# Whole kernel, first version: on-chip bucket sort of edges by receiver block, then a chunked online-softmax graph attention layer with ELU, residual and layernorm, in hand-synchronised Bass

A Trainium2 kernel in raw Bass, reviewed for correctness before it was run.

## The reference

~~~python
import numpy as np
import jax
import jax.numpy as jnp
def _softmax(x, axis=-1):
    return jax.nn.softmax(x, axis=axis)
def _gelu(x):
    return jax.nn.gelu(x, approximate=True)
def _silu(x):
    return jax.nn.silu(x)
def _sigmoid(x):
    return jax.nn.sigmoid(x)
def _layernorm(x, axis=-1, eps=1e-05):
    m = jnp.mean(x, axis=axis, keepdims=True)
    v = jnp.var(x, axis=axis, keepdims=True)
    return (x - m) / jnp.sqrt(v + eps)
def _scatter_add(tgt, idx, src, axis=0):
    return tgt.at[idx].add(src)
def _segment_sum(src, seg, n):
    return jax.ops.segment_sum(src, seg, n)
kernel_name = 'mk_gnn_resnorm_d1_gnn_r8_8cd8c2'
def setup_inputs(seed: int=0):
    np.random.seed(seed)
    _w = jnp.asarray
    def _rec_inputs():
        import jax
        import jax.numpy as jnp
        _gk = jax.random.key(seed)
        x = -0.000202 + 1 * jax.random.normal(jax.random.fold_in(_gk, 1), (6250, 128), jnp.float32)
        _s = jax.random.randint(jax.random.fold_in(_gk, 2), (100000,), 0, 6250, jnp.int32)
        _d = jax.random.randint(jax.random.fold_in(_gk, 3), (100000,), 0, 6250, jnp.int32)
        _loop = jnp.arange(6250, dtype=jnp.int32)
        src = jnp.concatenate([_s, _d, _loop])
        dst = jnp.concatenate([_d, _s, _loop])
        _o = jnp.argsort(dst, stable=True)
        src = src[_o]
        dst = dst[_o]
        edge_attr_128 = -6.47781e-05 + 0.999943 * jax.random.normal(jax.random.fold_in(_gk, 11), (206250, 128), jnp.float32)
        return (x, src, dst, edge_attr_128)
    x, src, dst, edge_attr_128 = _rec_inputs()
    def _L0_gnn_setup():
        import jax, jax.numpy as jnp
        import numpy as np
        N_NODES = 6250
        N_EDGES = 200000
        F = 128
        UNITS = 128
        def leaky_relu2(x):
            return jnp.where(x > 0, x, 0.2 * x)
        def glorot(key, shape):
            lim = np.sqrt(6.0 / (shape[0] + shape[1]))
            return jax.random.uniform(key, shape, jnp.float32, -lim, lim)
        key = jax.random.key(seed)
        ks = jax.random.split(key, 8)
        node = jax.random.normal(ks[0], (N_NODES, F), jnp.float32)
        edge = jax.random.normal(ks[1], (N_EDGES, F), jnp.float32)
        edge_index = jax.random.randint(ks[2], (N_EDGES, 2), 0, N_NODES, jnp.int64)
        W_lin = glorot(ks[3], (F, UNITS))
        b_lin = jnp.zeros((UNITS,), jnp.float32)
        W_att = glorot(ks[4], (2 * F, UNITS))
        b_att = jnp.zeros((UNITS,), jnp.float32)
        w_alpha = glorot(ks[5], (UNITS, 1))
        return {'node': node, 'edge': edge, 'edge_index': edge_index, 'W_lin': W_lin, 'b_lin': b_lin, 'W_att': W_att, 'b_att': b_att, 'w_alpha': w_alpha}
    _L0_gnn_all = _L0_gnn_setup()
    _L0_gnn_in = {k: v for k, v in _L0_gnn_all.items() if k in ('W_lin', 'b_lin', 'W_att', 'b_att', 'w_alpha')}
    del _L0_gnn_all
    return {'x': x, 'src': src, 'dst': dst, 'edge_attr_128': edge_attr_128, 'L0_gnn_W_lin': _L0_gnn_in['W_lin'], 'L0_gnn_b_lin': _L0_gnn_in['b_lin'], 'L0_gnn_W_att': _L0_gnn_in['W_att'], 'L0_gnn_b_att': _L0_gnn_in['b_att'], 'L0_gnn_w_alpha': _L0_gnn_in['w_alpha']}
def reference(x, src, dst, edge_attr_128, L0_gnn_W_lin, L0_gnn_b_lin, L0_gnn_W_att, L0_gnn_b_att, L0_gnn_w_alpha):
    import jax
    import jax.numpy as jnp
    def _L0_gnn_ref(node, edge, edge_index, W_lin, b_lin, W_att, b_att, w_alpha):
        import jax, jax.numpy as jnp
        import numpy as np
        N_NODES = 6250
        N_EDGES = 200000
        F = 128
        UNITS = 128
        def leaky_relu2(x):
            return jnp.where(x > 0, x, 0.2 * x)
        def glorot(key, shape):
            lim = np.sqrt(6.0 / (shape[0] + shape[1]))
            return jax.random.uniform(key, shape, jnp.float32, -lim, lim)
        recv = edge_index[:, 0]
        send = edge_index[:, 1]
        n_in = node[recv]
        n_out = node[send]
        wn_out = n_out @ W_lin + b_lin
        e_ij = leaky_relu2(jnp.concatenate([n_in, n_out], axis=-1) @ W_att + b_att)
        a_ij = (e_ij @ w_alpha)[:, 0]
        seg_max = jax.ops.segment_max(a_ij, recv, num_segments=N_NODES)
        seg_max = jnp.where(jnp.isfinite(seg_max), seg_max, 0.0)
        a_exp = jnp.exp(a_ij - seg_max[recv])
        denom = jax.ops.segment_sum(a_exp, recv, num_segments=N_NODES)
        alpha = a_exp / jnp.maximum(denom[recv], 1e-12)
        n_i = jax.ops.segment_sum(alpha[:, None] * wn_out, recv, num_segments=N_NODES)
        return jax.nn.elu(n_i)
    edge_index_t = jnp.stack([src, dst], axis=1)
    x = _layernorm(x + _L0_gnn_ref(x, edge_attr_128, edge_index_t, L0_gnn_W_lin, L0_gnn_b_lin, L0_gnn_W_att, L0_gnn_b_att, L0_gnn_w_alpha), axis=-1)
    return x
_drawn_inputs = setup_inputs
def setup_inputs(seed=0):
    import zlib
    import numpy as np
    out = dict(_drawn_inputs(seed))
    spreads = {'L0_gnn_b_lin': (0.0, 0.1), 'L0_gnn_b_att': (0.0, 0.8)}
    factors = {}
    for name, (base, spread) in spreads.items():
        noise = np.random.default_rng([zlib.crc32(name.encode()), seed]).standard_normal(out[name].shape)
        drawn = base * np.exp(spread * noise) if base else spread * noise
        out[name] = jnp.asarray(drawn.astype(out[name].dtype))
    for name, factor in factors.items():
        out[name] = (out[name] * factor).astype(out[name].dtype)
    return out
~~~

## The kernel

A first version; none has passed the check yet.

The kernel projects every node to P, Q and V and keeps P on chip. It sorts the edges by receiver block through a counted, ranked scatter into DRAM. It then walks 452 chunks of 512 edges, gathers sender rows, and forms logits with one-hot matmuls. A running per-node maximum, denominator and weighted sum are kept per block, and ELU, the residual and layernorm finish in SBUF. The five engines run a software pipeline ordered only by explicit semaphores, with six gather slots and double or triple buffers for several of the other stages.

~~~python
from contextlib import ExitStack
import concourse.bass as bass
from concourse import mybir
F32 = mybir.dt.float32
BF16 = mybir.dt.bfloat16
I32 = mybir.dt.int32
U16 = mybir.dt.uint16
ALU = mybir.AluOpType
ACT = mybir.ActivationFunctionType
AX_X = mybir.AxisListType.X
P = 128
BIG = float(2.0 ** 100)
PAD = 255
CAP = 60.0
EPS = 1e-5
SLOPE = 0.2
def gnn_kernel(nc, x, src, dst, w_lin, b_lin, w_att, b_att, w_alpha, out):
    N, F = x.shape
    E = src.shape[0]
    NB = -(-N // P)
    TAIL = N - (NB - 1) * P
    T = -(-E // P)
    FULL = E // T
    REST = E - FULL * T
    C = 4
    CHUNK = C * P
    NCH = (P * T) // CHUNK + NB
    AHEAD = 2
    U = 6
    W = (NCH + U) * C
    R = 2 * F + 1
    HALF = 13
    PAIRS = T // (2 * HALF)
    assert F == P and PAIRS * 2 * HALF == T and NCH == 452
    SEGS = [4, 10, 24, 24]
    assert sum(SEGS) == PAIRS
    seg_cols = [2 * HALF * n for n in SEGS]
    seg_from = [sum(seg_cols[:i]) for i in range(len(SEGS))]
    SEGMAX = max(seg_cols)
    table = nc.dram_tensor("qv_table", [NB * P, 2 * F], F32, kind="Internal").ap()
    sorted_list = nc.dram_tensor("sorted_list", [P * W, 1], I32, kind="Internal").ap()
    blocks_dram = nc.dram_tensor("chunk_blocks", [1, 4 * P], I32, kind="Internal").ap()
    with ExitStack() as ctx:
        def sb(name, shape, dt):
            return ctx.enter_context(nc.sbuf_tensor(name, shape, dt))
        def psum(name, shape, dt):
            return ctx.enter_context(nc.psum_tensor(name, shape, dt))
        def sem(name):
            return ctx.enter_context(nc.semaphore(name))
        identf = sb("identf", [P, P], F32)
        identb = sb("identb", [P, P], BF16)
        big_ident = sb("big_ident", [P, P], BF16)
        before = sb("before", [P, P], F32)
        onesf = sb("onesf", [P, P], F32)
        lane_i = sb("lane_i", [P, P], I32)
        lane = sb("lane", [P, P], BF16)
        bucket_i = sb("bucket_i", [P, NB], I32)
        bucket = sb("bucket", [P, NB], F32)
        pick = sb("pick", [2 * C, C, P], BF16)
        ones_row = sb("ones_row", [1, CHUNK], BF16)
        neg_big = sb("neg_big", [1, P], BF16)
        x_sb = sb("x_sb", [P, NB, F], F32)
        w3 = sb("w3", [P, 3 * F], F32)
        bias3 = sb("bias3", [1, 3 * F], F32)
        w_row = sb("w_row", [P, F], F32)
        x_turn = sb("x_turn", [P, 2, F], F32)
        xT = sb("xT", [P, 2, P], F32)
        qv_out = sb("qv_out", [P, 2, 2 * F], F32)
        parts_mem = sb("parts_mem", [P, NB * 3 * F], BF16)
        sums = sb("sums", [P, NB, F + 1], F32)
        peak = sb("peak", [P, NB], F32)
        recv = sb("recv", [P, T], I32)
        send = sb("send", [P, T], I32)
        word = sb("word", [P, T], I32)
        block_of = sb("block_of", [P, T], BF16)
        place = sb("place", [P, T], F32)
        addr = sb("addr", [P, T], I32)
        match = sb("match", [P, SEGMAX], BF16)
        count = sb("count", [P, SEGMAX], F32)
        totals = sb("totals", [P, NB], F32)
        run = sb("run", [P, NB], F32)
        nb_f = sb("nb_f", [P, NB], F32)
        nb_i = sb("nb_i", [P, NB], I32)
        ends = sb("ends", [P, NB], F32)
        chunk_i = sb("chunk_i", [P, 4], I32)
        chunk_no = sb("chunk_no", [P, 4], F32)
        passed = sb("passed", [P, 4, NB], F32)
        blk_f = sb("blk_f", [P, 4], F32)
        blk_i = sb("blk_i", [P, 4], I32)
        staged = sb("staged", [P, 2, 2, HALF], I32)
        words = sb("words", [P, W], I32)
        senders = sb("senders", [P, W], I32)
        lanes = sb("lanes", [P, W], BF16)
        blocks = sb("blocks", [1, 4 * P], I32)
        index = sb("index", [P, U, C], I32)
        rows = sb("rows", [P, U, C, R], F32)
        onehot = sb("onehot", [P, U, C, P], BF16)
        onehotT = sb("onehotT", [P, 3, CHUNK], BF16)
        leaky = sb("leaky", [P, CHUNK], F32)
        sloped = sb("sloped", [P, 2, CHUNK], F32)
        waste = sb("waste", [P, C, F], F32)
        logit = sb("logit", [P, 2, C], F32)
        logit_parts = sb("logit_parts", [P, 2, 2 * C], BF16)
        logitT = sb("logitT", [2 * C, 2, P], BF16)
        chunk_max = sb("chunk_max", [P, 1], F32)
        new_max = sb("new_max", [P, 1], F32)
        peak_hi = sb("peak_hi", [P, 3], BF16)
        peak_lo = sb("peak_lo", [P, 3], BF16)
        rounded = sb("rounded", [P, 1], F32)
        growth = sb("growth", [P, 2], F32)
        shrink = sb("shrink", [P, 2], F32)
        below = sb("below", [P, C], F32)
        capped = sb("capped", [P, 2, C], F32)
        weight = sb("weight", [P, 2, C], F32)
        weighted = sb("weighted", [P, 2, C, P], F32)
        recip = sb("recip", [P, NB], F32)
        stats = sb("stats", [P, NB, 6], F32)
        moments = sb("moments", [P, NB, 2], F32)
        onehotT_ps = psum("onehotT_ps", [P, 2, 2 * CHUNK], BF16)
        hidden_ps = psum("hidden_ps", [P, 2, CHUNK], F32)
        masked_ps = psum("masked_ps", [P, CHUNK], F32)
        sums_ps = psum("sums_ps", [P, CHUNK], F32)
        logitT_ps = psum("logitT_ps", [2 * C, 2 * CHUNK], BF16)
        peak_ps = psum("peak_ps", [P, 4, P], F32)
        turn_ps = (masked_ps, sums_ps)
        p_parts = parts_mem[:].rearrange("p (b s f) -> p b s f", s=3, f=F)
        elu_work = parts_mem[:].bitcast(F32)[:, 0:NB * F].rearrange("p (b f) -> p b f", f=F)
        p_f32 = sums[:, :, 0:F]
        filled = sem("filled")
        consts = sem("consts")
        consts_v = sem("consts_v")
        edges_in = sem("edges_in")
        x_in = sem("x_in")
        weights_in = sem("weights_in")
        prepared = sem("prepared")
        counted = sem("counted")
        totals_ps = sem("totals_ps")
        based = sem("based")
        ranked = sem("ranked")
        addressed = sem("addressed")
        seg_ready = sem("seg_ready")
        padded = sem("padded")
        scatter_staged = sem("scatter_staged")
        scattered = [sem("scattered0"), sem("scattered1")]
        blk_ready = sem("blk_ready")
        blk_stored = sem("blk_stored")
        blk_loaded = sem("blk_loaded")
        x_staged = sem("x_staged")
        xT_ps = sem("xT_ps")
        xT_ready = sem("xT_ready")
        pqv_ps = sem("pqv_ps")
        p_ready = sem("p_ready")
        qv_ready = sem("qv_ready")
        qv_stored = [sem("qv_stored0"), sem("qv_stored1")]
        words_in = sem("words_in")
        unpacked = sem("unpacked")
        split = sem("split")
        indexed = sem("indexed")
        gathered = [sem(f"gathered{r}") for r in range(U)]
        onehot_ready = sem("onehot_ready")
        onehotT_done = sem("onehotT_done")
        onehotT_ready = sem("onehotT_ready")
        hidden_done = sem("hidden_done")
        sloped_ready = sem("sloped_ready")
        leaky_ready = sem("leaky_ready")
        logit_ready = sem("logit_ready")
        logit_hi_ready = sem("logit_hi_ready")
        logit_lo_ready = sem("logit_lo_ready")
        logitT_done = sem("logitT_done")
        logitT_ready = sem("logitT_ready")
        masked_done = sem("masked_done")
        chunk_max_ready = sem("chunk_max_ready")
        new_max_ready = sem("new_max_ready")
        peak_hi_ready = sem("peak_hi_ready")
        peak_lo_ready = sem("peak_lo_ready")
        rounded_ready = sem("rounded_ready")
        growth_ready = sem("growth_ready")
        peak_ready = sem("peak_ready")
        edge_peak_done = sem("edge_peak_done")
        below_ready = sem("below_ready")
        capped_ready = sem("capped_ready")
        weight_ready = sem("weight_ready")
        shrink_ready = sem("shrink_ready")
        weighted_ready = sem("weighted_ready")
        chunk_sums_done = sem("chunk_sums_done")
        sums_ready = sem("sums_ready")
        finish = sem("finish")
        exp_done = sem("exp_done")
        sqrt_done = sem("sqrt_done")
        normed = sem("normed")
        stored = sem("stored")
        BODIES = NCH // U
        PAIRS_X = NB // 2
        assert NB % 2 == 1
        def chunks(eng, step):
            for j in range(U):
                step(0, j)
            with eng.Fori(1, BODIES) as i:
                for j in range(U):
                    step(i, j)
            for j in range(NCH - BODIES * U):
                step(BODIES, j)
        def past(k, n):
            return not isinstance(k, int) or k >= n
        block = ctx.enter_context(nc.Block())
        @block.sync
        def _(sp):
            sp.wait_ge(filled, 4)
            for t, a in ((recv, src), (send, dst)):
                sp.dma_start(t[0:FULL, :], a[0:FULL * T].rearrange("(p c) -> p c", c=T)).then_inc(edges_in, 16)
                sp.dma_start(t[FULL:FULL + 1, 0:REST],
                             a[FULL * T:E].rearrange("(p c) -> p c", p=1)).then_inc(edges_in, 16)
            sp.dma_start(w3[:, 0:F], w_att[0:F, :]).then_inc(weights_in, 16)
            sp.dma_start(w3[:, F:2 * F], w_att[F:2 * F, :]).then_inc(weights_in, 16)
            sp.dma_start(w3[:, 2 * F:3 * F], w_lin).then_inc(weights_in, 16)
            sp.dma_start(bias3[0:1, 0:F], b_att.rearrange("(a d) -> a d", a=1)).then_inc(weights_in, 16)
            sp.dma_start(bias3[0:1, 2 * F:3 * F], b_lin.rearrange("(a d) -> a d", a=1)).then_inc(weights_in, 16)
            sp.dma_start(w_row[:], w_alpha.rearrange("d a -> a d").to_broadcast([P, F])).then_inc(weights_in, 16)
            sp.dma_start(x_sb[:, 0:NB - 1, :],
                         x[0:(NB - 1) * P, :].rearrange("(b p) f -> p b f", p=P)).then_inc(x_in, 16)
            sp.dma_start(x_sb[0:TAIL, NB - 1, :], x[(NB - 1) * P:N, :]).then_inc(x_in, 16)
            sp.wait_ge(filled, 5)
            sp.dma_start(sorted_list.rearrange("(p w) a -> p (w a)", w=W), words[:]).then_inc(padded, 16)
            def store_rows(b, j):
                sp.wait_ge(qv_ready, b + 1)
                sp.dma_start(table[bass.ds(b * P, P), :], qv_out[:, j, :]).then_inc(qv_stored[j], 16)
            with sp.Fori(0, PAIRS_X) as i:
                for j in (0, 1):
                    store_rows(i * 2 + j, j)
            store_rows(NB - 1, 0)
            sp.wait_ge(blk_ready, 1)
            sp.dma_start(blocks_dram.rearrange("a (p g) -> (a p) g", g=4), blk_i[:]).then_inc(blk_stored, 16)
            sp.wait_ge(blk_stored, 16)
            sp.dma_start(blocks[:], blocks_dram).then_inc(blk_loaded, 16)
            sp.wait_ge(scattered[0], 16 * HALF * PAIRS)
            sp.wait_ge(scattered[1], 16 * HALF * PAIRS)
            sp.dma_start(words[:], sorted_list.rearrange("(p w) a -> p (w a)", w=W)).then_inc(words_in, 16)
            sp.wait_ge(normed, NB)
            sp.dma_start(out[0:(NB - 1) * P, :].rearrange("(b p) f -> p b f", p=P),
                         x_sb[:, 0:NB - 1, :]).then_inc(stored, 16)
            sp.dma_start(out[(NB - 1) * P:N, :], x_sb[0:TAIL, NB - 1, :]).then_inc(stored, 16)
            sp.wait_ge(qv_stored[0], 16 * (PAIRS_X + 1))
            sp.wait_ge(qv_stored[1], 16 * PAIRS_X)
            sp.wait_ge(stored, 32)
        @block.gpsimd
        def _(pool):
            g = nc.gpsimd
            g.iota(lane_i[:], pattern=[[1, P]], base=0, channel_multiplier=0).then_inc(consts, 1)
            g.iota(bucket_i[:], pattern=[[1, NB]], base=0, channel_multiplier=0).then_inc(consts, 1)
            g.iota(chunk_i[:], pattern=[[1, 4]], base=0, channel_multiplier=4).then_inc(consts, 1)
            pool.wait_ge(filled, 10)
            for t, one in ((identf, 1.0), (identb, 1.0), (big_ident, BIG)):
                g.affine_select(out=t[:], in_=t[:], compare_op=ALU.not_equal, fill=one, base=0,
                                pattern=[[-1, P]], channel_multiplier=1).then_inc(consts, 1)
            g.affine_select(out=before[:], in_=before[:], compare_op=ALU.is_gt, fill=0.0, base=0,
                            pattern=[[1, P]], channel_multiplier=-1).then_inc(consts, 1)
            g.affine_select(out=pick[:], in_=pick[:], compare_op=ALU.not_equal, fill=1.0, base=0,
                            pattern=[[-1, C], [0, P]], channel_multiplier=1).then_inc(consts, 1)
            pool.wait_ge(consts, 8)
            g.affine_select(out=pick[:], in_=pick[:], compare_op=ALU.not_equal, fill=1.0, base=-C,
                            pattern=[[-1, C], [0, P]], channel_multiplier=1).then_inc(consts, 1)
            pool.wait_ge(padded, 16)
            with pool.Fori(0, PAIRS) as i:
                for h in (0, 1):
                    pool.wait_ge(scatter_staged, i * 2 + h + 1)
                    for c in range(HALF):
                        g.indirect_dma_start(
                            out=sorted_list, in_=staged[:, h, 1, c:c + 1], in_offset=None,
                            out_offset=bass.IndirectOffsetOnAxis(ap=staged[:, h, 0, c:c + 1], axis=0),
                        ).then_inc(scattered[h], 16)
            pool.wait_ge(qv_stored[0], 16 * (PAIRS_X + 1))
            pool.wait_ge(qv_stored[1], 16 * PAIRS_X)
            def gather(i, j):
                k = i * U + j
                pool.wait_ge(indexed, k + 1)
                if past(k, U):
                    pool.wait_ge(chunk_sums_done, k - U + 1)
                for c in range(C):
                    g.indirect_dma_start(
                        out=rows[:, j, c, 0:2 * F], out_offset=None, in_=table,
                        in_offset=bass.IndirectOffsetOnAxis(ap=index[:, j, c:c + 1], axis=0),
                    ).then_inc(gathered[j], 16)
            chunks(pool, gather)
            for k in range(NCH, NCH + AHEAD):
                gather(k // U, k % U)
        @block.scalar
        def _(act):
            a = nc.scalar
            act.wait_ge(x_in, 32)
            def stage_x(b, j):
                if past(b, 2):
                    act.wait_ge(xT_ps, b - 1)
                a.activation(x_turn[:, j, :], x_sb[:, bass.ds(b, 1), :].rearrange("p a f -> p (a f)"),
                             ACT.Copy).then_inc(x_staged, 1)
            def copy_xT(b, j):
                act.wait_ge(xT_ps, b + 1)
                a.activation(xT[:, j, :], turn_ps[j][:, 0:P], ACT.Copy).then_inc(xT_ready, 1)
            def copy_pqv(i, j):
                b = i * 2 + j
                act.wait_ge(pqv_ps, b + 1)
                a.activation(p_f32[:, bass.ds(b, 1), :].rearrange("p a f -> p (a f)"),
                             hidden_ps[:, j, 0:F], ACT.Copy).then_inc(p_ready, 1)
                if past(b, 2):
                    act.wait_ge(qv_stored[j], i * 16)
                a.activation(qv_out[:, j, :], hidden_ps[:, j, F:3 * F], ACT.Copy).then_inc(qv_ready, 1)
            def copy_pair(i):
                for j in (0, 1):
                    stage_x(i * 2 + j, j)
                for j in (0, 1):
                    copy_xT(i * 2 + j, j)
                for j in (0, 1):
                    copy_pqv(i, j)
            copy_pair(0)
            with act.Fori(1, PAIRS_X) as i:
                copy_pair(i)
            stage_x(NB - 1, 0)
            copy_xT(NB - 1, 0)
            copy_pqv(PAIRS_X, 0)
            def stage(i, h):
                if past(i, 1):
                    act.wait_ge(scattered[h], i * (16 * HALF))
                at = (i * 2 + h) * HALF
                a.activation(staged[:, h, 0, :], addr[:, bass.ds(at, HALF)], ACT.Copy)
                a.activation(staged[:, h, 1, :], word[:, bass.ds(at, HALF)], ACT.Copy).then_inc(scatter_staged, 1)
            done = 0
            for s, n in enumerate(SEGS):
                act.wait_ge(seg_ready, s + 1)
                if s == 0:
                    for h in (0, 1):
                        stage(0, h)
                with act.Fori(max(done, 1), done + n) as i:
                    for h in (0, 1):
                        stage(i, h)
                done += n
            def stage_index(k, r, rounds):
                if past(k, U):
                    act.wait_ge(gathered[r], rounds * (16 * C))
                a.activation(index[:, r, :], senders[:, bass.ds(k * C, C)], ACT.Copy).then_inc(indexed, 1)
            def copy_onehotT(k, j):
                act.wait_ge(onehotT_done, k + 1)
                if past(k, 3):
                    act.wait_ge(edge_peak_done, k - 2)
                a.activation(onehotT[:, j % 3, :], onehotT_ps[:, j % 2, 0:CHUNK], ACT.Copy).then_inc(onehotT_ready, 1)
            def slope(k, j):
                act.wait_ge(hidden_done, k + 1)
                if past(k, 2):
                    act.wait_ge(leaky_ready, k - 1)
                a.activation(sloped[:, j % 2, :], hidden_ps[:, j % 2, :], ACT.Copy, scale=SLOPE).then_inc(sloped_ready, 1)
            def copy_logitT(k, j):
                act.wait_ge(logitT_done, k + 1)
                if past(k, 2):
                    act.wait_ge(masked_done, k - 1)
                a.activation(logitT[:, j % 2, :], logitT_ps[:, 0:P], ACT.Copy).then_inc(logitT_ready, 1)
            def exponentials(k, j):
                act.wait_ge(growth_ready, k + 1)
                if past(k, 2):
                    act.wait_ge(sums_ready, k - 1)
                a.activation(shrink[:, j % 2:j % 2 + 1], growth[:, j % 2:j % 2 + 1], ACT.Exp).then_inc(shrink_ready, 1)
                act.wait_ge(capped_ready, k + 1)
                if past(k, 2):
                    act.wait_ge(weighted_ready, k - 1)
                a.activation(weight[:, j % 2, :], capped[:, j % 2, :], ACT.Exp).then_inc(weight_ready, 1)
            act.wait_ge(unpacked, 3)
            for k in range(U - 1):
                stage_index(k, k, 0)
            copy_onehotT(0, 0)
            copy_onehotT(1, 1)
            slope(0, 0)
            slope(1, 1)
            copy_logitT(0, 0)
            def step(i, j):
                k = i * U + j
                exponentials(k, j)
                copy_onehotT(k + 2, j + 2)
                slope(k + 2, j + 2)
                copy_logitT(k + 1, j + 1)
                stage_index(k + U - 1, (j + U - 1) % U, i + (j >= 1))
            chunks(act, step)
            act.wait_ge(finish, 4)
            a.activation(elu_work, elu_work, ACT.Exp).then_inc(exp_done, 1)
            act.wait_ge(finish, 9)
            a.activation(recip[:], recip[:], ACT.Sqrt).then_inc(sqrt_done, 1)
        @block.tensor
        def _(pe):
            t = nc.tensor
            pe.wait_ge(consts, 9)
            pe.wait_ge(filled, 15)
            pe.wait_ge(counted, NB)
            t.matmul(peak_ps[:, 0, 0:NB], before[:], totals[:], start=True, stop=True)
            t.matmul(peak_ps[:, 1, 0:NB], onesf[:], totals[:], start=True, stop=True).then_inc(totals_ps, 1)
            pe.wait_ge(weights_in, 6 * 16)
            def turn_x(b, j):
                if past(b, 2):
                    pe.wait_ge(xT_ready, b - 1)
                pe.wait_ge(x_staged, b + 1)
                t.transpose(turn_ps[j][:, 0:P], x_turn[:, j, :], identf[:]).then_inc(xT_ps, 1)
            def project(b, j):
                pe.wait_ge(xT_ready, b + 1)
                if past(b, 2):
                    pe.wait_ge(qv_ready, b - 1)
                t.matmul(hidden_ps[:, j, 0:3 * F], xT[:, j, :], w3[:], start=True, stop=False)
                t.matmul(hidden_ps[:, j, 0:3 * F], onesf[0:1, :], bias3[:], start=False, stop=True).then_inc(pqv_ps, 1)
            def pair(i):
                for j in (0, 1):
                    turn_x(i * 2 + j, j)
                for j in (0, 1):
                    project(i * 2 + j, j)
            pair(0)
            with pe.Fori(1, PAIRS_X) as i:
                pair(i)
            turn_x(NB - 1, 0)
            project(NB - 1, 0)
            def turn_onehot(k, j):
                pe.wait_ge(onehot_ready, k + 1)
                if past(k, 2):
                    pe.wait_ge(onehotT_ready, k - 1)
                for c in range(C):
                    mm = t.transpose(onehotT_ps[:, j % 2, c * P:(c + 1) * P], onehot[:, j % U, c, :], identb[:])
                mm.then_inc(onehotT_done, 1)
            def turn_logit(k, j):
                pe.wait_ge(logit_lo_ready, k + 1)
                if past(k, 1):
                    pe.wait_ge(logitT_ready, k)
                t.transpose(logitT_ps[:, 0:P], logit_parts[:, j % 2, :], identb[:]).then_inc(logitT_done, 1)
            def hidden(k, j, rounds):
                b = pe.value_load(blocks[0:1, bass.ds(k, 1)], min_val=0, max_val=NB - 1)
                pe.wait_ge(onehotT_ready, k + 1)
                pe.wait_ge(gathered[j % U], rounds * (16 * C))
                if past(k, 2):
                    pe.wait_ge(leaky_ready, k - 1)
                for c in range(C):
                    here = hidden_ps[:, j % 2, c * P:(c + 1) * P]
                    for s in range(3):
                        t.matmul(here, onehotT[:, j % 3, c * P:(c + 1) * P],
                                 p_parts[:, bass.ds(b, 1), s, :].rearrange("p a f -> p (a f)"),
                                 start=(s == 0), stop=False)
                    mm = t.matmul(here, identf[:], rows[:, j % U, c, 0:F], start=False, stop=True)
                mm.then_inc(hidden_done, 1)
            def mask(k, j):
                pe.wait_ge(logitT_ready, k + 1)
                if past(k, 1):
                    pe.wait_ge(chunk_max_ready, k)
                whole = masked_ps[:]
                t.matmul(whole, neg_big[:], ones_row[:], start=True, stop=False, skip_group_check=True)
                t.matmul(whole, big_ident[:], onehotT[:, j % 3, :], start=False, stop=False, skip_group_check=True)
                for c in range(C):
                    mm = t.matmul(whole[:, c * P:(c + 1) * P], pick[:, c, :], logitT[:, j % 2, :],
                                  start=False, stop=(c == C - 1), skip_group_check=True)
                mm.then_inc(masked_done, 1)
            def edge_peak(k, j):
                pe.wait_ge(peak_lo_ready, k + 1)
                if past(k, 1):
                    pe.wait_ge(below_ready, k)
                for c in range(C):
                    here = peak_ps[:, 0, c:c + 1]
                    lhs = onehotT[:, j % 3, c * P:(c + 1) * P]
                    t.matmul(here, lhs, peak_hi[:, j % 3:j % 3 + 1], start=True, stop=False)
                    mm = t.matmul(here, lhs, peak_lo[:, j % 3:j % 3 + 1], start=False, stop=True)
                mm.then_inc(edge_peak_done, 1)
            def chunk_sums(k, j):
                pe.wait_ge(weighted_ready, k + 1)
                if past(k, 1):
                    pe.wait_ge(sums_ready, k)
                for c in range(C):
                    mm = t.matmul(sums_ps[:, 0:F + 1], weighted[:, j % 2, c, :], rows[:, j % U, c, F:R],
                                  start=(c == 0), stop=(c == C - 1))
                mm.then_inc(chunk_sums_done, 1)
            pe.wait_ge(blk_loaded, 16)
            pe.wait_ge(split, 6)
            for k in (0, 1):
                turn_onehot(k, k)
            for k in (0, 1):
                hidden(k, k, 1)
            turn_logit(0, 0)
            mask(0, 0)
            edge_peak(0, 0)
            def step(i, j):
                k = i * U + j
                turn_onehot(k + 2, j + 2)
                turn_logit(k + 1, j + 1)
                hidden(k + 2, j + 2, i + 1 + (j + 2) // U)
                mask(k + 1, j + 1)
                chunk_sums(k, j)
                edge_peak(k + 1, j + 1)
            chunks(pe, step)
        @block.vector
        def _(dve):
            v = nc.vector
            v.memset(recv[:, REST:], NB * P - 1).then_inc(filled, 1)
            v.memset(send[:, REST:], 0).then_inc(filled, 1)
            v.memset(x_sb[:, NB - 1, :], 0.0).then_inc(filled, 1)
            v.memset(bias3[:], 0.0).then_inc(filled, 1)
            v.memset(words[:], PAD).then_inc(filled, 1)
            v.memset(identf[:], 0.0).then_inc(filled, 1)
            v.memset(identb[:], 0.0).then_inc(filled, 1)
            v.memset(big_ident[:], 0.0).then_inc(filled, 1)
            v.memset(before[:], 1.0).then_inc(filled, 1)
            v.memset(pick[:], 0.0).then_inc(filled, 1)
            v.memset(onesf[:], 1.0).then_inc(filled, 1)
            v.memset(ones_row[:], 1.0).then_inc(filled, 1)
            v.memset(neg_big[:], -BIG).then_inc(filled, 1)
            v.memset(peak[:], -BIG).then_inc(filled, 1)
            v.memset(rows[:, :, :, 2 * F:R], 1.0).then_inc(filled, 1)
            dve.wait_ge(consts, 3)
            v.tensor_copy(lane[:], lane_i[:]).then_inc(consts_v, 1)
            v.tensor_copy(bucket[:], bucket_i[:]).then_inc(consts_v, 1)
            v.tensor_copy(chunk_no[:], chunk_i[:]).then_inc(consts_v, 1)
            dve.wait_ge(edges_in, 64)
            v.tensor_scalar(addr[:], recv[:], 7, None, ALU.arith_shift_right).then_inc(prepared, 1)
            dve.wait_ge(prepared, 1)
            v.tensor_scalar(recv[:], recv[:], P - 1, None, ALU.bitwise_and).then_inc(prepared, 1)
            v.tensor_copy(block_of[:], addr[:]).then_inc(prepared, 1)
            dve.wait_ge(prepared, 3)
            v.scalar_tensor_tensor(out=word[:], in0=send[:], scalar=256.0, in1=recv[:],
                                   op0=ALU.mult, op1=ALU.add).then_inc(prepared, 1)
            dve.wait_ge(consts_v, 3)
            with dve.Fori(0, NB) as b:
                dve.wait_ge(counted, b)
                v.tensor_scalar(place[:], block_of[:], bucket[:, bass.ds(b, 1)], None, ALU.is_equal,
                                ALU.add, accum_out=totals[:, bass.ds(b, 1)]).then_inc(counted, 1)
            dve.wait_ge(totals_ps, 1)
            v.tensor_scalar(nb_i[:], peak_ps[:, 1, 0:NB], float(CHUNK - 1), None, ALU.add).then_inc(based, 1)
            dve.wait_ge(based, 1)
            v.tensor_scalar(nb_i[:], nb_i[:], CHUNK.bit_length() - 1, None, ALU.arith_shift_right).then_inc(based, 1)
            dve.wait_ge(based, 2)
            v.tensor_copy(nb_f[:], nb_i[:]).then_inc(based, 1)
            dve.wait_ge(based, 3)
            v.tensor_tensor_scan(ends[:], nb_f[:], nb_f[:], 0.0, ALU.add, ALU.max).then_inc(based, 1)
            dve.wait_ge(based, 4)
            v.tensor_tensor(run[:], ends[:], nb_f[:], ALU.subtract).then_inc(based, 1)
            dve.wait_ge(based, 5)
            v.scalar_tensor_tensor(out=run[:], in0=run[:], scalar=float(CHUNK), in1=peak_ps[:, 0, 0:NB],
                                   op0=ALU.mult, op1=ALU.add).then_inc(based, 1)
            v.tensor_tensor(passed[:], ends[:].unsqueeze(1).to_broadcast([P, 4, NB]),
                            chunk_no[:].unsqueeze(2).to_broadcast([P, 4, NB]), ALU.is_le).then_inc(based, 1)
            dve.wait_ge(based, 7)
            v.tensor_reduce(blk_f[:], passed[:], AX_X, ALU.add).then_inc(based, 1)
            dve.wait_ge(based, 8)
            v.tensor_scalar(blk_i[:], blk_f[:], float(NB - 1), None, ALU.min).then_inc(blk_ready, 1)
            for s, (at, n) in enumerate(zip(seg_from, seg_cols)):
                with dve.Fori(0, NB) as b:
                    base = (b + s * NB) * 4
                    dve.wait_ge(ranked, base)
                    v.tensor_scalar(match[:, 0:n], block_of[:, at:at + n], bucket[:, bass.ds(b, 1)], None,
                                    ALU.is_equal).then_inc(ranked, 1)
                    dve.wait_ge(ranked, base + 1)
                    v.tensor_tensor_scan(count[:, 0:n], match[:, 0:n], match[:, 0:n], run[:, bass.ds(b, 1)],
                                         ALU.add, ALU.max).then_inc(ranked, 1)
                    dve.wait_ge(ranked, base + 2)
                    v.copy_predicated(place[:, at:at + n], match[:, 0:n].bitcast(U16), count[:, 0:n]).then_inc(ranked, 1)
                    v.tensor_copy(run[:, bass.ds(b, 1)], count[:, n - 1:n]).then_inc(ranked, 1)
                dve.wait_ge(ranked, (s + 1) * NB * 4)
                cols = slice(at, at + n)
                v.tensor_scalar(recv[:, cols], place[:, cols], -1.0, None, ALU.add).then_inc(addressed, 1)
                dve.wait_ge(addressed, 3 * s + 1)
                v.tensor_scalar(send[:, cols], recv[:, cols], P - 1, None, ALU.bitwise_and).then_inc(addressed, 1)
                dve.wait_ge(addressed, 3 * s + 2)
                v.tensor_scalar(recv[:, cols], recv[:, cols], 7, None, ALU.arith_shift_right).then_inc(addressed, 1)
                dve.wait_ge(addressed, 3 * s + 3)
                v.scalar_tensor_tensor(out=addr[:, cols], in0=send[:, cols], scalar=float(W), in1=recv[:, cols],
                                       op0=ALU.mult, op1=ALU.add).then_inc(seg_ready, 1)
            dve.wait_ge(p_ready, NB)
            for s in range(3):
                v.tensor_copy(p_parts[:, :, s, :], p_f32).then_inc(split, 1)
                dve.wait_ge(split, 2 * s + 1)
                if s < 2:
                    v.tensor_tensor(p_f32, p_f32, p_parts[:, :, s, :], ALU.subtract).then_inc(split, 1)
                    dve.wait_ge(split, 2 * s + 2)
            v.memset(sums[:], 0.0).then_inc(split, 1)
            dve.wait_ge(words_in, 16)
            v.tensor_scalar(senders[:], words[:], 8, None, ALU.arith_shift_right).then_inc(unpacked, 1)
            dve.wait_ge(unpacked, 1)
            v.tensor_scalar(words[:], words[:], 255, None, ALU.bitwise_and).then_inc(unpacked, 1)
            dve.wait_ge(unpacked, 2)
            v.tensor_copy(lanes[:], words[:]).then_inc(unpacked, 1)
            dve.wait_ge(unpacked, 3)
            dve.wait_ge(weights_in, 6 * 16)
            dve.wait_ge(blk_loaded, 16)
            def make_onehot(k, j):
                v.tensor_tensor(onehot[:, j % U], lane[:].unsqueeze(1).to_broadcast([P, C, P]),
                                lanes[:, bass.ds(k * C, C)].unsqueeze(2).to_broadcast([P, C, P]),
                                ALU.is_equal).then_inc(onehot_ready, 1)
            def logits(k, j):
                if past(k, 1):
                    dve.wait_ge(logit_ready, k)
                dve.wait_ge(sloped_ready, k + 1)
                v.tensor_tensor(leaky[:], hidden_ps[:, j % 2, :], sloped[:, j % 2, :], ALU.max).then_inc(leaky_ready, 1)
                dve.wait_ge(leaky_ready, k + 1)
                for c in range(C):
                    dot = v.tensor_tensor_reduce(waste[:, c, :], leaky[:, c * P:(c + 1) * P], w_row[:], 1.0, 0.0,
                                                 ALU.mult, ALU.add, logit[:, j % 2, c:c + 1])
                dot.then_inc(logit_ready, 1)
            def split_logits(k, j):
                dve.wait_ge(logit_ready, k + 1)
                if past(k, 2):
                    dve.wait_ge(logitT_done, k - 1)
                parts = logit_parts[:, j % 2, :]
                v.tensor_copy(parts[:, 0:C], logit[:, j % 2, :]).then_inc(logit_hi_ready, 1)
                dve.wait_ge(logit_hi_ready, k + 1)
                v.tensor_tensor(parts[:, C:2 * C], logit[:, j % 2, :], parts[:, 0:C],
                                ALU.subtract).then_inc(logit_lo_ready, 1)
            def raise_peak(k, j, b):
                dve.wait_ge(masked_done, k + 1)
                v.tensor_reduce(chunk_max[:], masked_ps[:], AX_X, ALU.max).then_inc(chunk_max_ready, 1)
                dve.wait_ge(chunk_max_ready, k + 1)
                if past(k, 1):
                    dve.wait_ge(peak_ready, k)
                at = peak[:, bass.ds(b, 1)]
                v.tensor_tensor(new_max[:], chunk_max[:], at, ALU.max).then_inc(new_max_ready, 1)
                hi, lo = peak_hi[:, j % 3:j % 3 + 1], peak_lo[:, j % 3:j % 3 + 1]
                dve.wait_ge(new_max_ready, k + 1)
                v.tensor_copy(hi, new_max[:]).then_inc(peak_hi_ready, 1)
                dve.wait_ge(peak_hi_ready, k + 1)
                v.tensor_tensor(lo, new_max[:], hi, ALU.subtract).then_inc(peak_lo_ready, 1)
                dve.wait_ge(peak_lo_ready, k + 1)
                v.tensor_tensor(rounded[:], hi, lo, ALU.add).then_inc(rounded_ready, 1)
                dve.wait_ge(rounded_ready, k + 1)
                if past(k, 2):
                    dve.wait_ge(shrink_ready, k - 1)
                v.tensor_tensor(growth[:, j % 2:j % 2 + 1], at, rounded[:], ALU.subtract).then_inc(growth_ready, 1)
                dve.wait_ge(growth_ready, k + 1)
                v.tensor_tensor(at, hi, lo, ALU.add).then_inc(peak_ready, 1)
            def exponent(k, j):
                dve.wait_ge(edge_peak_done, k + 1)
                v.tensor_tensor(below[:], logit[:, j % 2, :], peak_ps[:, 0, 0:C], ALU.subtract).then_inc(below_ready, 1)
                dve.wait_ge(below_ready, k + 1)
                if past(k, 2):
                    dve.wait_ge(weight_ready, k - 1)
                v.tensor_scalar(capped[:, j % 2, :], below[:], CAP, None, ALU.min).then_inc(capped_ready, 1)
            def weigh(k, j):
                dve.wait_ge(weight_ready, k + 1)
                if past(k, 2):
                    dve.wait_ge(chunk_sums_done, k - 1)
                v.tensor_tensor(weighted[:, j % 2], onehot[:, j % U],
                                weight[:, j % 2, :].unsqueeze(2).to_broadcast([P, C, P]),
                                ALU.mult).then_inc(weighted_ready, 1)
            def add_sums(k, j, b):
                dve.wait_ge(chunk_sums_done, k + 1)
                dve.wait_ge(shrink_ready, k + 1)
                if past(k, 1):
                    dve.wait_ge(sums_ready, k)
                at = sums[:, bass.ds(b, 1), :].rearrange("p a f -> p (a f)")
                v.scalar_tensor_tensor(out=at, in0=at, scalar=shrink[:, j % 2:j % 2 + 1], in1=sums_ps[:, 0:F + 1],
                                       op0=ALU.mult, op1=ALU.add).then_inc(sums_ready, 1)
            def block_at(k):
                return dve.value_load(blocks[0:1, bass.ds(k, 1)], min_val=0, max_val=NB - 1)
            for k in range(3):
                make_onehot(k, k)
            logits(0, 0)
            split_logits(0, 0)
            raise_peak(0, 0, block_at(0))
            def step(i, j):
                k = i * U + j
                b, following = block_at(k), block_at(k + 1)
                exponent(k, j)
                logits(k + 1, j + 1)
                split_logits(k + 1, j + 1)
                weigh(k, j)
                make_onehot(k + 3, j + 3)
                raise_peak(k + 1, j + 1, following)
                add_sums(k, j, b)
            chunks(dve, step)
            dve.wait_ge(sums_ready, NCH)
            v.tensor_scalar(recip[:], sums[:, :, F], 1e-12, None, ALU.max).then_inc(finish, 1)
            dve.wait_ge(finish, 1)
            v.reciprocal(recip[:], recip[:]).then_inc(finish, 1)
            dve.wait_ge(finish, 2)
            n = sums[:, :, 0:F]
            v.tensor_tensor(n, n, recip[:].unsqueeze(2).to_broadcast([P, NB, F]), ALU.mult).then_inc(finish, 1)
            dve.wait_ge(finish, 3)
            v.tensor_scalar(elu_work, n, 0.0, None, ALU.min).then_inc(finish, 1)
            v.scalar_tensor_tensor(out=x_sb[:], in0=n, scalar=0.0, in1=x_sb[:], op0=ALU.max, op1=ALU.add).then_inc(finish, 1)
            dve.wait_ge(finish, 5)
            dve.wait_ge(exp_done, 1)
            v.scalar_tensor_tensor(out=x_sb[:], in0=elu_work, scalar=-1.0, in1=x_sb[:], op0=ALU.add, op1=ALU.add).then_inc(finish, 1)
            dve.wait_ge(finish, 6)
            for b in range(NB):
                last = v.bn_stats(stats[:, b, :], x_sb[:, b, :])
            last.then_inc(finish, 1)
            dve.wait_ge(finish, 7)
            for b in range(NB):
                last = v.bn_aggr(moments[:, b, :], stats[:, b, :])
            last.then_inc(finish, 1)
            dve.wait_ge(finish, 8)
            v.tensor_scalar(recip[:], moments[:, :, 1], EPS, None, ALU.add).then_inc(finish, 1)
            dve.wait_ge(sqrt_done, 1)
            v.reciprocal(recip[:], recip[:]).then_inc(finish, 1)
            dve.wait_ge(finish, 10)
            for b in range(NB):
                v.tensor_scalar(x_sb[:, b, :], x_sb[:, b, :], moments[:, b, 0:1], recip[:, b:b + 1],
                                ALU.subtract, ALU.mult).then_inc(normed, 1)
_INS = ["x", "src", "dst", "L0_gnn_W_lin", "L0_gnn_b_lin", "L0_gnn_W_att", "L0_gnn_b_att", "L0_gnn_w_alpha"]
def kernel(**inputs):
    import numpy as _np
    import concourse.bacc as _bacc
    from concourse import mybir as _mybir
    from concourse.bass_utils import run_bass_kernel_spmd as _run
    nc = _bacc.Bacc("TRN2", target_bir_lowering=False, num_devices=1)
    arrays, args = {}, []
    for name in _INS:
        a = _np.ascontiguousarray(inputs[name])
        arrays[f"in_{name}"] = a
        args.append(nc.dram_tensor(f"in_{name}", a.shape, _mybir.dt.from_np(a.dtype), kind="ExternalInput").ap())
    shape = inputs["x"].shape
    args.append(nc.dram_tensor("out_0", shape, F32, kind="ExternalOutput").ap())
    gnn_kernel(nc, *args)
    r = _run(nc, [arrays], core_ids=[0])
    return r.results[0]["out_0"]
~~~

## The check

The check is the build for the chip, then a run in the instruction-level simulator with its race detector on. The run must end, and the outputs must be finite and agree with the reference within bounds. The ways it can end:

A. it passes
B. a data race: two accesses to the same memory (SBUF, PSUM or DRAM) that nothing orders, a PSUM bank conflict among them
C. a semaphore race: a wait that different increments can meet, or an increment or clear that is not ordered with a wait and can change what the wait sees
D. deadlock or hang: instructions wait on each other for ever, whether the build finds the cycle, the simulator stops, or the run times out
E. NaN or inf turns up in an output or on the way
F. wrong values: finite, but they differ from the reference by more than the check allows
G. a read of memory that was never written or still holds another tile's data, or an access out of bounds
H. the build refuses the kernel: no space, an operand or instruction that the hardware rules do not allow, or a check of the builder such as low-precision accumulation
I. the chip stops the program with an error

## The review, before the run

**Sizes.** NB=49, T=1612, FULL=127, REST=1526, NCH=403+49=452 and W=1832, so all three asserts hold. The blocks need at most 451 chunks. PSUM uses exactly 8 banks: 2+2+1+1+1+1. The SBUF tensors add up to about 211,740 bytes per partition, or about 212,450 if each is padded to 32. The Trainium skill's SBUF page leaves about 208 KiB (212,992) on trn2. It fits, with almost no margin.

**Sort.** `before` keeps m>p, so `peak_ps[:, 0]` is an exclusive prefix over partitions. `run` starts at 512 times the block's first chunk plus that prefix. The scan gives a 1-based rank, and `place - 1` splits into lane `&127` and column `>>7`. Every value stays below 2^24, so fp32 arithmetic is exact. The 86 filler edges go to node 6271, which is never output. PAD=255 yields sender 0 and an all-zero one-hot row. All of `sorted_list` is filled before `padded` releases the scatters.

**DMA semaphores.** ACT waits `scattered[h] >= i*208` when exactly 13·i DMAs have been issued on it, so no later DMA can fill the count. `gathered[r]` works the same way: the round passed to `stage_index` equals k//U, and `hidden` uses (k+2)//U+1. Slot reuse in `gather` waits `chunk_sums_done >= k-U+1`, which follows both PE readers of the slot. `qv_stored[j] >= i*16` is also exact.

**Tail.** Indices are staged to 456, column 1828 of 1832. Gathers run to 453, one-hots to 454 and `hidden` to 453. `stage_index(456)` needs 76 rounds on slot 0, and chunks 0, 6, …, 450 supply 76.

**Pipeline cycle.** In step k, PE's `turn_logit(k+1)` needs DVE's `split_logits(k+1)`, which needs the slope from ACT step k-1. `hidden(k+2)` needs ACT's `copy_onehotT(k+2)`, which follows `exponentials(k)`. That needs `edge_peak(k)`, the last work of PE step k-1. `mask(k+1)` precedes `raise_peak(k+1)`, which precedes `edge_peak(k+1)`; `chunk_sums(k)` precedes `add_sums(k)`. No cycle found. The earlier phases also run forward.

**Buffers and banks.** `onehotT` has three slots released by `edge_peak_done >= k-2`. `hidden_ps` is released by `leaky_ready`, after ACT's read through `sloped_ready`. `masked_ps`, `sums_ps`, `logitT_ps` and `peak_ps` each wait for their reader. The projection phase reuses `hidden_ps`, `masked_ps` and `sums_ps`; the first chunk's gather waits on all stored rows, which orders the handover. `elu_work` aliases `p_parts`, and `hidden(453)` precedes `chunk_sums(451)` on PE. Same-engine DVE read-after-write pairs carry a wait or a transitive one. `word` relies on in-order DVE completion before `seg_ready`.

**PSUM accumulation.** Each column group in `hidden` and `edge_peak` closes before the next `start=True`. Cleared bits therefore do not harm finished data. `mask` starts once over the whole bank and then only adds.

**Numerics.** -2^100+2^100 is exactly 0, so matched entries hold the logit. The hi/lo rounded peak is the same value in `edge_peak`, `growth` and `peak`, so it cancels in the softmax. The first shrink is exp(-2^100)=0 on a zero sum. PAD exponents are capped at 60 and multiplied by 0. Three bf16 parts hold P in full. Receiver is `src` and sender is `dst`, as in the reference. `finish` counts 1 to 10 match the waits at 4 and 9.

**Uninitialised reads.** `place` is fully written by the counting loop. The table tail comes from zeroed `x_sb` lanes, and the ones column of `rows` is outside the gathers.

**Least trust.** The builder's rules around the ranking and counting loops: `bucket[:, bass.ds(b, 1)]` and `run[:, bass.ds(b, 1)]` as register-addressed scalar pointers, a dynamic `accum_out`, a U16 mask beside fp32 data in `copy_predicated`, and merging size-1 strided dimensions in `rearrange`. Next come the 13 unordered scatters into `sorted_list`. Their addresses are disjoint, but a checker that takes the whole tensor as the target would call them a race. No line found makes any of these fail.

A 0.50, B 0.11, C 0.03, D 0.06, E 0.02, F 0.07, G 0.03, H 0.17, I 0.01

Forecast: A

## The result

The version passed the check.

## Why

The pass shows that the build accepted every operand, that the race detector found nothing, and that the values were within bounds. No earlier try or run with a part left out is shown. What follows is therefore worked from the code, and every slip named below was not run.

**Scatter and staging.** `staged` has two halves, each with its own semaphore. ACT's `act.wait_ge(scattered[h], i * (16 * HALF))` asks for i·208, and no more than 13·i scatters on that half can have been issued by then. The count can only be met by all of them finishing. With one semaphore shared by both halves, scatters of the other half could fill the count.

**Gather slots.** `pool.wait_ge(chunk_sums_done, k - U + 1)` holds back the gather until `chunk_sums(k-6)`, the slot's last reader, is done. The PE side asks for `rounds * (16 * C)`. The next round cannot start before that reader finishes, so the count is exact. For the last chunk gathered, 453, slot 3 has seen 76 rounds, and `i + 1 + (j + 2) // U` gives 76 at i=75, j=1.

**Ring phases.** Slots are chosen by `j % 2`, `j % 3` and `j % U`, not by k. This works because U=6 is divisible by 2 and by 3. With U=4, `copy_onehotT(k + 2, j + 2)` would put chunks 5 and 6 both in `onehotT` slot 2.

**PSUM banks.** `onehotT_ps` is declared `[P, 2, 2 * CHUNK]` in BF16, which gives each half 2 KiB and so its own bank. ACT copies one half while PE may write the other. Declared with `CHUNK`, both halves would share one bank. The Trainium skill's page "PSUM — Partial Sum Buffer" says that two engines on the same bank and quadrant at once raise an error. The other shared banks wait for their reader, for example `pe.wait_ge(chunk_max_ready, k)` before `mask`.

**Accumulation order in `mask`.** The bank starts at -2^100. The one-hot term cancels that to exactly 0 on matching lanes, and only then is the logit added. Adding the logit before the cancelling term would round it away, because fp32 spacing just below 2^100 is 2^76.

**The running maximum.** `edge_peak`, `rounded` and `peak` all use the same hi+lo sum, so rounding of the maximum cancels in the softmax. Storing `new_max` in `peak` would leave the old sums scaled by a slightly different maximum than their weights used. `add_sums(k)` runs after `raise_peak(k+1)`, but `growth` and `shrink` have two slots, so chunk k keeps its own factor.

**Alias at the end.** `elu_work` lies over `p_parts`. DVE writes it after `dve.wait_ge(sums_ready, NCH)`. `add_sums(451)` needs `chunk_sums(451)`, and in PE's `step` that follows `hidden(k + 2, ...)`, here `hidden(453)`. If `chunk_sums` stood before `hidden` in `step`, the cover would come instead through `raise_peak(452)`, which DVE runs before `add_sums(451)` and which waits for `mask(452)`, issued after `hidden(453)`.

**Space.** The SBUF tensors sum to 211,736 bytes per partition against about 212,992. A seventh slot in `rows` alone adds 4,112 bytes.

The evidence does not settle how the detector judges the many scatters into `sorted_list`. It may resolve their disjoint addresses or not compare them at all. It also does not settle how far the result lies inside the bounds.

## On a chip

The Trainium skill's page "ScalarE: Activation LUTs" measures `exp` as off by up to 165 ULP and `sqrt` by up to 58 over inputs in [1,2), and nothing shown says whether the simulator models those tables. From the code, some same-engine orderings, such as `word` being finished before `seg_ready`, rest on in-order completion rather than on a wait of their own; no run on a chip is shown.

## The review in hindsight

The forecast was right. Two steps decided it. One was matching each DMA wait to the number of DMAs issued by then, as in "ACT waits `scattered[h] >= i*208` when exactly 13·i DMAs have been issued on it". The other was walking one step of the pipeline across PE, ACT and DVE and finding no cycle of waits. The tail counts (456, 454, 453, 76 rounds) and the order of `hidden(453)` before `chunk_sums(451)` closed the places where a prefetching loop usually overruns.

There are two real gaps, neither of which changed the answer. The review checked slot releases in terms of k, but the code indexes by j. It never said that 6 must be divisible by 2 and 3 for the two to agree. It counted eight PSUM banks without saying why each half of `onehotT_ps` owns a whole one, which is what keeps ACT and PE apart there.

The doubts it listed as least trusted, the register-addressed scalar pointers and the 13 unordered scatters, were fairly marked as unproved. The pass shows that they were accepted.

## What to carry to other kernels

In a hand-synchronised pipeline, check at each DMA wait that the count needs the full completion of every DMA that can have been issued on that semaphore by then; otherwise a later DMA's increments may help to fill it. When rings are indexed by position in an unrolled body, check that the unroll factor is a multiple of every ring depth. For each alias or reused bank, name the last reader and find the chain of waits from it to the new writer, including the prefetched trips past the end. In PSUM, check that double buffers used by two engines fall in different banks and that large cancelling terms are summed before small ones.
